# A change to a kernel

A Trainium2 kernel in raw Bass. Each change is traced through the code before it is run; then its result is given, and at the end why.

## The inputs

The reference program's inputs, by name, type and shape:

~~~text
x: float32 [8, 128, 256]
ctx_2048: float32 [8, 128, 256]
L0_attn_Wq: float32 [256, 256]
L0_attn_Wk: float32 [256, 256]
L0_attn_Wv: float32 [256, 256]
L0_attn_Wo: float32 [256, 256]
L0_xattn_ssm_kernel: float32 [16, 256]
L0_xattn_D: float32 [16]
L0_ffn_gate_W_packed: int32 [2048, 128]
L0_ffn_gate_scales: float32 [2048, 8]
L0_ffn_up_W_packed: int32 [2048, 128]
L0_ffn_up_scales: float32 [2048, 8]
L0_ffn_down_W_packed: int32 [256, 1024]
L0_ffn_down_scales: float32 [256, 64]
~~~

## The kernel

This version passes the check below. Parts that the changes do not touch are left out, as marked.

~~~python
from contextlib import ExitStack
import concourse.bass as bass
from concourse import mybir
F32, F16, BF16, I32 = mybir.dt.float32, mybir.dt.float16, mybir.dt.bfloat16, mybir.dt.int32
F8, U8 = mybir.dt.float8e4, mybir.dt.uint8
ACT = mybir.ActivationFunctionType
ALU = mybir.AluOpType
AX = mybir.AxisListType
P = 128
B = 8
D = 256
CHUNKS = D // P
H = 16
DH = D // H
HD = 8
NPAIR = 5
NUNIQ = 36
NSLOT = 8
DIAG = 11
YROW = 52
MLP = 2048
STEPS = MLP // D
UNITS = STEPS * 4
RW = 4
HALF = 512
EPS = 1e-5
SCALE = 1.0 / 128 ** 0.5
NEG = -1.0e30
W_GAIN = 16.0
MAX_GAIN = 8.0
DECODE_GAIN = 2.0 ** 6 * W_GAIN
UP_SCALE = 1.0 / W_GAIN
def build(nc, x_d, ctx_d, wqkv_d, wo_d, ker_d, skip_d, gu_scale_d, down_scale_d, codes_d, out_d):
    scr = nc.dram_tensor("qk_scratch", (2, 2, 2, DH, H, HALF), F16, kind="Internal").ap()
    kscr = nc.dram_tensor("kscr", (H, 384, 2), F16, kind="Internal").ap()
    ctx = ExitStack()
    with ctx:
        def sb(name, shape, dt=F32):
            return ctx.enter_context(nc.sbuf_tensor(name, shape, dt))
        def sem(name):
            return ctx.enter_context(nc.semaphore(name))
        def view(ap, dims, offset=0):
            return bass.AP(ap.tensor, ap.offset + offset, [list(ap.ap[0])] + [list(d) for d in dims])
        X = sb("X", [P, B, D])
        XN = sb("XN", [P, B, D])
        xTh = sb("xTh", [P, CHUNKS, B * P], F16)
        xTl = sb("xTl", [P, CHUNKS, B * P], F16)
        w16 = sb("w16", [P, 2, CHUNKS, 3, D], F16)
        wqkvh, wqkvl = w16[:, 0], w16[:, 1]
        W32 = w16[:, :, :, :, :].rearrange("p a b c d -> p (a b c d)").bitcast(F32).rearrange("p (n w) -> p n w", n=2)
        wo = sb("wo", [P, CHUNKS, D])
        Ys = sb("Ys", [P, H, 2, B, YROW])
        arena = sb("arena", [P, 9728])
        kx = arena[:, 0:3072].rearrange("p (m b h i) -> p m b h i", m=2, b=B, h=H)
        KVR = 4
        KV = arena[:, 3072:5632].bitcast(F16).rearrange("p (r m s n) -> p r m s n", r=KVR, m=2, s=2)
        T = arena[:, 5632:9728].bitcast(F16).rearrange("p (h l s) -> p h l s", h=H, s=2)
        KPR = 2
        kvp = sb("kvp", [P, KPR, 2, 320])
        taps = sb("taps", [H, 384])
        taps16 = sb("taps16", [H, 384, 2], F16)
        Z = arena[:, 0:4096].rearrange("p (r n) -> p r n", r=2)
        spare = XN[:, :, :].rearrange("p b d -> p (b d)")
        xh32 = xTh[:, :, :].rearrange("p c t -> p (c t)").bitcast(F32)
        xl32 = xTl[:, :, :].rearrange("p c t -> p (c t)").bitcast(F32)
        SOON = 2
        def codes(j):
            return (spare[:, 0:768] if j < SOON else arena[:, 5632 + 768 * (j % 2):6400 + 768 * (j % 2)]).bitcast(I32)
        def scales(j):
            return spare[:, 768:1536] if j < SOON else arena[:, 7168 + 768 * (j % 2):7936 + 768 * (j % 2)]
        def bits(j):
            return (xh32[:, 0:384] if j < SOON else arena[:, 8704:9088]).bitcast(I32)
        def bits2(j):
            return (xl32[:, 0:768] if j < SOON else arena[:, 4608:5376]).bitcast(I32)
# ... lines 75 to 80 left out
        QK = sb("QK", [P, 2, 2, H // 2, HALF], F16)
        late = QK[:, 0].rearrange("p a b c -> p (a b c)").bitcast(F32)
        VR = 4
        val = late[:, 0:2048].rearrange("p (r t) -> p r t", r=VR)
        IR = 4
# ... lines 86 to 88 left out
        PR = 4
        PT = sb("PT", [P, PR, 4, P])
# ... lines 91 to 102 left out
        R = sb("R", [P, 2, 2 * H, HD])
# ... lines 104 to 123 left out
        psum = ctx.enter_context(nc.psum_tensor("bank", [P, 8, 512], F32))
# ... lines 125 to 129 left out
        s_toep = [sem(f"s_toep{g}") for g in range(2)]
# ... lines 131 to 146 left out
        s_kscr = sem("s_kscr")
        s_kv = [sem("s_kv0"), sem("s_kv1")]
        s_kvh = sem("s_kvh")
        s_kvl = [sem("s_kvl0"), sem("s_kvl1")]
        s_y, s_ys = [sem(f"s_y{c}") for c in range(2)], [sem(f"s_ys{c}") for c in range(2)]
# ... lines 152 to 174 left out
        s_ilv = sem("s_ilv")
        s_fin, s_out = sem("s_fin"), sem("s_out")
        block = ctx.enter_context(nc.Block())
        CONV_EARLY = 8
        EARLY = 4
        DECODE_AHEAD = 7
        WARM = (13, 2, 1)
        ORDER = ([(j, n, g) for g in range(2) for j in range(EARLY) for n in range(2)]
                 + [(j, n, g) for j in range(EARLY, STEPS) for n in range(2) for g in range(2)])
        last_of = {j: u for u, (j, _, _) in enumerate(ORDER)}
        def late_decode(u, at):
            j, rest = divmod(u - at + DECODE_AHEAD, 4)
            return [j] if rest == 0 and EARLY <= j < STEPS else []
        def lo_done(u):
            return (s_ilv, u + 1) if u < 2 * EARLY - 1 else (s_il, u - 2 * EARLY + 2)
        def conv_bank(h, lc):
            return bank[2 + (2 * h + lc) % 4] if h < CONV_EARLY else bank[6 + lc]
        def head_group(g):
            return g % 2, [4 * (g // 2) + j for j in range(4)]
        def load_codes(q, j):
            r = j % 2
            if j == 0:
                q.wait_ge(s_xt, 4)
            if j == SOON:
                for lc in range(2):
                    q.wait_ge(s_y[lc], H)
            before = j - 1 if j < SOON else j - 2
            if before >= 0:
                q.wait_ge(s_w32, 2 * (before + 1))
            q.dma_start(codes(j), codes_d[j]).then_inc(s_code[r], 16)
            q.dma_start(scales(j)[:, 0:512], bass.AP(
                gu_scale_d.tensor, gu_scale_d.offset + j * 8 * 512,
                [[512, 8], [0, 16], [1, 512]])).then_inc(s_code[r], 16)
            q.dma_start(scales(j)[:, 512:768], bass.AP(
                down_scale_d.tensor, down_scale_d.offset + j * 8 * D,
                [[D, 8], [0, 16], [1, D]])).then_inc(s_code[r], 16)
        @block.sync
        def _(sp):
            def load_x(pr, n):
                sp.dma_start(X[:, 2 * pr:2 * pr + 2 * n, :],
                             x_d[2 * pr:2 * pr + 2 * n].rearrange("b t d -> t b d")).then_inc(s_x[pr], 16)
            def load_w(w):
                sp.dma_start(wqkv32[:, :, w, :],
                             wqkv_d[w].rearrange("(c p) n -> p c n", p=P)).then_inc(s_w[w], 16)
            def load_ctx(m):
                sp.dma_start(kx[:, m], ctx_d[m]).then_inc(s_ctx[m], 16)
            def load_skip():
                sp.dma_start(taps[:, :], ker_d).then_inc(s_skip, 16)
                sp.dma_start(skip[:, :], bass.AP(skip_d.tensor, skip_d.offset,
                                                 [[1, H], [1, 1]])).then_inc(s_skip, 16)
            def store_taps():
                sp.wait_ge(s_tap, 3)
                sp.dma_start(kscr, taps16[:, :, :]).then_inc(s_kscr, 16)
            def load_toeplitz(g):
                sp.wait_ge(s_kscr, 16)
                sp.dma_start(T[:, 8 * g:8 * g + 8, :, :].rearrange("p h l s -> p h (l s)"),
                             bass.AP(kscr.tensor, kscr.offset + 2 + 8 * g * 768,
                                     [[2, P], [768, 8], [1, 2 * D]])).then_inc(s_toep[g], 16)
            def load_wo():
                sp.dma_start(wo[:, :, :], wo_d.rearrange("(c p) n -> p c n", p=P)).then_inc(s_w[3], 16)
            def fill_minus():
                sp.wait_ge(s_const, 2)
                for g in range(2):
                    for par in range(2):
                        sp.dma_start(QK[64 * par + 48:64 * par + 50, g, 1],
                                     view(minus, [[0, H // 2], [1, HALF]])).then_inc(s_minus, 16)
            def store_qk(g, k, m):
                sp.wait_ge(s_qkl, 4 * g + 2 * k + m + 1)
                for part in range(2):
                    sp.dma_start(scr[g, k, part, :, 8 * m:8 * m + 8],
                                 nat[g][k][:, m, part, :]).then_inc(s_scr[2 * g + k], 16)
            def pack_qk(g, k):
                sp.wait_ge(s_scr[2 * g + k], 64)
                for par in range(2):
                    for first, parts, row in ((0, 2, 0), (0, 1, 32)) if k == 0 else ((0, 1, 0), (0, 2, 16)):
                        src = scr[g, k, first:first + parts, :, par::2].rearrange("s d h t -> (s d) h t")
                        rows = 64 * par + row
                        sp.dma_start(QK[rows:rows + 16 * parts, g, k, :, :],
                                     src).then_inc(s_pack[g][k], 16)
            def max_rows(b):
                sp.wait_ge(s_mt, b + 1)
                for par in range(2):
                    rows = 64 * par + 48
                    sp.dma_start(QK[rows:rows + 2, b // 4, 0, :, P * (b % 4):P * (b % 4) + P],
                                 mT[H * par:H * par + H, b % 2, :]).then_inc(s_rows[b % 2], 16)
            def early_codes(j):
                load_codes(sp, j)
# ... lines 262 to 295 left out
            early_codes(3)
            max_rows(5)
            max_rows(6)
            max_rows(7)
            for j in range(EARLY, STEPS):
                load_codes(sp, j)
            for b in range(0, B, 2):
                sp.wait_ge(s_fin, b + 2)
                sp.dma_start(out_d[b:b + 2].rearrange("b t d -> t b d"), XN[:, b:b + 2, :]).then_inc(s_out, 16)
            sp.wait_ge(s_out, 16 * B // 2)
        @block.gpsimd
        def _(pool):
            g_ = nc.gpsimd
            z = [0]
            def own(ins):
                z[0] += 1
                ins.then_inc(s_zero, 1)
                pool.wait_ge(s_zero, z[0])
            own(g_.memset(ident[:, :], 0.0))
            g_.affine_select(out=ident[:, :], in_=ident[:, :], compare_op=ALU.not_equal, fill=1.0, base=0,
# ... lines 316 to 319 left out
            def rstds(ln, n0, n):
                if ln == 0:
                    own(g_.tensor_scalar(veps[:, n0:n0 + n], mv[:, n0:n0 + n, 1], EPS, None, ALU.add))
                    g_.tensor_tensor(rstd[:, n0:n0 + n], veps[:, n0:n0 + n], nhalf[:, n0:n0 + n],
                                     ALU.pow).then_inc(s_rstd[ln], n)
                else:
                    own(g_.tensor_tensor(rstd[:, n0:n0 + n], veps[:, n0:n0 + n], nhalf[:, n0:n0 + n], ALU.pow))
                    g_.tensor_scalar(shift[:, n0:n0 + 1], mv[:, n0:n0 + 1, 0], rstd[:, n0:n0 + 1], -1.0,
                                     ALU.mult, ALU.mult).then_inc(s_rstd[ln], 1)
            def rstd_x(n0, n):
                pool.wait_ge(s_mv[0], n0 + n)
                rstds(0, n0, n)
            def make_ones():
                g_.memset(vaug[:, :, :, DH:DH + 1], 1.0).then_inc(s_const, 1)
# ... lines 334 to 338 left out
            for m, keep, base in ((above, ALU.is_ge, 0), (below, ALU.is_ge, -1)):
                sign = 1 if m is above else -1
                own(g_.memset(m[:, :], 0.0))
                for rows in half:
                    own(g_.affine_select(out=m[rows, :], in_=m[rows, :], compare_op=keep, fill=NEG, base=base,
                                         pattern=[[-sign, 65]], channel_multiplier=sign))
            own(g_.memset(identb[:, :], 0.0))
            g_.affine_select(out=identb[:, :], in_=identb[:, :], compare_op=ALU.not_equal, fill=1.0, base=0,
                             pattern=[[-1, P]], channel_multiplier=1).then_inc(s_const, 1)
            def products(h):
                m = 1
                if h >= KPR:
                    pool.wait_ge(s_kvl[1], h - KPR + 1)
                a = kx[:, m, :, h, :]
                g_.tensor_tensor(
                    view(kvp[:, h % KPR, m, :], [[40, B], [8, NPAIR], [1, HD]]),
                    view(a, [[12 * H, B], [0, NPAIR], [1, HD]]),
                    view(a, [[12 * H, B], [1, NPAIR], [1, HD]]), ALU.mult).then_inc(s_kv[1], 1)
            def kv_lo(h):
                pool.wait_ge(s_kvh, h + 1)
                g_.tensor_tensor(KV[:, h % KVR, 1, 1, :], kvp[:, h % KPR, 1, :], KV[:, h % KVR, 1, 0, :],
                                 ALU.subtract).then_inc(s_kvl[1], 1)
            pool.wait_ge(s_ctx[1], 16)
            for h in range(KPR):
                products(h)
            own(g_.memset(later[:, :], 1.0))
# ... lines 365 to 372 left out
            def max_pieces(b):
                r = b % 2
                pool.wait_ge(s_mhi, b + 1)
                hi = view(mp[:, r], [[16, 2], [4, 2], [1, 4]])
                lo = view(mp[:, r], [[16, 2], [4, 2], [1, 4]], 8)
                by_half = [[4, 2], [8, 2], [1, 4]]
                g_.tensor_tensor(lo, view(ms[:, r], by_half), hi, ALU.subtract).then_inc(s_mch, 1)
            def conv_products(b, lc):
                r = b % 2
                if lc == 0:
                    pool.wait_ge(s_qx, b + 1)
                    if b >= 2:
                        pool.wait_ge(s_r, 2 * (b - 1))
                if b == 0:
                    pool.wait_ge(s_wrap, 8)
                rows, convolved, q = 1024 * lc, YROW * (B * lc + b), 16 * H * lc
                every = [2 * B * YROW, H]
                g_.tensor_tensor(view(Z[:, r], [[64, H], [1, NPAIR], [NSLOT, HD]], rows),
                                 view(Ys[:, 0, 0], [every, [DIAG, NPAIR], [1, HD]], convolved),
                                 view(qx[:, r], [[16, H], [1, NPAIR], [1, HD]], q), ALU.mult).then_inc(s_z, 1)
                g_.tensor_tensor(view(Z[:, r], [[64, H], [1, 3], [NSLOT, HD]], rows + NPAIR),
                                 view(Ys[:, 0, 0], [every, [DIAG - 1, 3], [1, HD]], convolved + DIAG - 1),
                                 view(qx[:, r], [[16, H], [-1, 3], [1, HD]], q + 7), ALU.mult).then_inc(s_z, 1)
            def decode_scale(j, nib):
                if nib == 0:
                    pool.wait_ge(s_bits, 5 * j + 5)
                    pool.wait_ge(s_code[j % 2], 48 * (j // 2 + 1))
                    if j == 0:
                        pool.wait_ge(s_v, B)
                    else:
                        pool.wait_ge(s_ffl, j)
                g_.tensor_tensor(W32[:, nib, :], bits(j)[:, 192 * nib:192 * nib + 192].bitcast(F8),
                                 scales(j), ALU.mult).then_inc(s_w32, 1)
            def act_lo(u):
                pool.wait_ge(s_ih, u + 1)
                if u >= IR:
                    pool.wait_ge(s_down, u - IR + 1)
                g_.tensor_tensor(il[:, u % IR], val[:, u % VR], ih[:, u % IR], ALU.subtract).then_inc(s_il, 1)
            def rstd_cross(b):
                pool.wait_ge(s_veps[1], b + 1)
                rstds(1, b, 1)
            def rstd_ffn(b):
                pool.wait_ge(s_veps[2], b + 1)
                rstds(2, b, 1)
            kv_lo(0)
            products(2)
            kv_lo(1)
            products(3)
            kv_lo(2)
            products(4)
            kv_lo(3)
            products(5)
            kv_lo(4)
            products(6)
            kv_lo(5)
            products(7)
            kv_lo(6)
            products(8)
            kv_lo(7)
            products(9)
            kv_lo(8)
            products(10)
            kv_lo(9)
            products(11)
            kv_lo(10)
            products(12)
            max_pieces(0)
            kv_lo(11)
            products(13)
# ... lines 442 to 500 left out
        def _(sc):
            s_ = nc.scalar
            def weight_hi(w):
                sc.wait_ge(s_w[w], 16)
                s_.activation(wqkvh[:, :, w, :], wqkv32[:, :, w, :], ACT.Copy).then_inc(s_wh, 1)
            def x_hi(pr):
                sc.wait_ge(s_xt, pr + 1)
                s_.activation(xTh[:, :, 256 * pr:256 * pr + 256].rearrange("p c (b t) -> p b c t", b=2),
                              bank[pr % 2][:, :].rearrange("p (b c t) -> p b c t", b=2, c=2),
                              ACT.Copy).then_inc(s_xth, 1)
            def q_hi(g, n):
                sc.wait_ge(s_qk, 4 * g + n + 1)
                s_.activation(nat[g][n // 2][:, n % 2, 0, :], bank[2 + n][:, :],
                              ACT.Copy).then_inc(s_qkh, 1)
            def v_out(b):
                sc.wait_ge(s_v, b + 1)
                s_.activation(vaug[:, b, :, 0:DH],
                              bank[6 + b % 2][:, 0:D].rearrange("p (h d) -> p h d", h=H),
                              ACT.Copy).then_inc(s_vs, 1)
            def kv_hi(h):
                for m in range(2):
                    sc.wait_ge(s_kv[m], h + 1)
                    if h >= KVR:
                        sc.wait_ge(s_y[m], h - KVR + 1)
                s_.activation(KV[:, h % KVR, :, 0, :], kvp[:, h % KPR, :, :], ACT.Copy).then_inc(s_kvh, 1)
            def conv_out(h, lc):
                sc.wait_ge(s_y[lc], h + 1)
                s_.activation(view(Ys[:, h, lc], [[YROW, B], [DIAG, NPAIR], [1, HD]]),
                              conv_bank(h, lc)[:, 0:320].rearrange("p (b d m) -> p b d m", b=B, d=NPAIR),
                              ACT.Copy).then_inc(s_ys[lc], 1)
            def wrap_round(g):
                for lc in range(2):
                    sc.wait_ge(s_ys[lc], 4 * g + 4)
                rows = Ys[:, 4 * g, 0]
                every = [YROW, 4 * 2 * B]
                s_.activation(view(rows, [every, [1, 4]], 4 * DIAG + 4), view(rows, [every, [1, 4]], 4 * DIAG),
                              ACT.Copy).then_inc(s_wrap, 1)
                s_.activation(view(rows, [every, [DIAG, 3], [1, 3]], HD),
                              view(rows, [every, [DIAG, 3], [1, 3]], DIAG + 5), ACT.Copy).then_inc(s_wrap, 1)
            def max_hi(b):
                sc.wait_ge(s_ms, b + 1)
                if b >= 2:
                    sc.wait_ge(s_mpt, b - 1)
                s_.activation(view(mp[:, b % 2], [[16, 2], [4, 2], [1, 4]]),
                              view(ms[:, b % 2], [[4, 2], [8, 2], [1, 4]]), ACT.Copy).then_inc(s_mhi, 1)
                exp_max(b)
            def exp_max(b):
                sc.wait_ge(s_ms, b + 1)
                if b >= 4:
                    sc.wait_ge(s_och, 4 * (b - 4) + 1)
                s_.activation(em[:, b % 4, :], ms[:, b % 2], ACT.Exp, scale=-SCALE * MAX_GAIN).then_inc(s_em, 1)
            def probs(b, p):
                n = 2 * b + p
                sc.wait_ge(s_stt, n + 1)
                if n >= 2:
                    sc.wait_ge(s_pv, 2 * (n - 1))
                s_.activation(PT[:, 2 * (n % 2):2 * (n % 2) + 2].rearrange("p g h t -> p g (h t)"), psum[:, 2:4, :],
                              ACT.Exp, scale=SCALE).then_inc(s_exp, 1)
            def pv_out(b):
                sc.wait_ge(s_pv, 4 * b + 4)
                if b >= 2:
                    sc.wait_ge(s_tok, b - 1)
                else:
                    sc.wait_ge(s_scr[3], 64)
                s_.activation(pvs[:, b % 2, :], bank[4 + b % 2][:, :], ACT.Copy).then_inc(s_pvs, 1)
            def w_hi_step(j):
                sc.wait_ge(s_w32, 2 * (j + 1))
                if j == 0:
                    for n in range(3):
                        sc.wait_ge(s_scr[n], 64)
                if j == 2:
                    sc.wait_ge(s_wl, 3)
                if j >= RW:
                    sc.wait_ge(s_down, last_of[j - RW] + 1)
                s_.activation(Wh[j % RW], W32[:, :, :], ACT.Copy, scale=DECODE_GAIN).then_inc(s_ffh, 1)
            def act_hi(u):
                sc.wait_ge(s_act, u + 1)
                if u >= IR:
                    sc.wait_ge(s_down, u - IR + 1)
                s_.activation(ih[:, u % IR], val[:, u % VR], ACT.Copy).then_inc(s_ih, 1)
            def gate_gelu(u):
                if u == 0:
                    sc.wait_ge(s_s, 2 * B)
                    sc.wait_ge(s_stt, 2 * B)
                sc.wait_ge(s_g, u + 1)
                if u >= VR:
                    sc.wait_ge(*lo_done(u - VR))
                s_.activation(val[:, u % VR], bank[2 * (u % 2)][:, :], ACT.Gelu_apprx_tanh,
                              scale=1.0 / W_GAIN).then_inc(s_gel, 1)
            def ln_eps(ln, b):
                sc.wait_ge(s_mv[ln], b + 1)
                s_.activation(veps[:, b:b + 1], mv[:, b, 1:2], ACT.Identity, bias=eps[:, 0:1]).then_inc(s_veps[ln], 1)
            def ln_apply(ln, b):
                sc.wait_ge(s_x1 if ln == 1 else s_x2, b + 1)
                sc.wait_ge(s_rstd[ln], b + 1)
                if ln == 1 and b == 0:
                    sc.wait_ge(s_w32, 2 * SOON)
                s_.activation(XN[:, b, :], X[:, b, :], ACT.Identity, bias=shift[:, b:b + 1],
                              scale=rstd[:, b:b + 1]).then_inc(s_xn[ln], 1)
            def take_heads(b):
                sc.wait_ge(s_ot, b + 1)
                if b >= 2:
                    sc.wait_ge(s_proj, b - 1)
                s_.activation(oT[:, b % 2], bank[7][:, 0:D].rearrange("p (c t) -> p c t", c=2),
                              ACT.Copy).then_inc(s_ott, 1)
            def take_out(b):
                sc.wait_ge(s_proj, b + 1)
                s_.activation(X[:, b, :], bank[7][:, 0:D], ACT.Copy).then_inc(s_x1, 1)
            def take_max(b):
                sc.wait_ge(s_mpt, b + 1)
                if b >= 2:
                    sc.wait_ge(s_rows[b % 2], 32 * (b // 2))
                s_.activation(mT[:, b % 2, :], bank[7][0:2 * H, 0:P],
                              ACT.Copy).then_inc(s_mt, 1)
            def take_query(b):
                sc.wait_ge(s_qt, b + 1)
                if b >= 2:
                    sc.wait_ge(s_z, 4 * (b - 2) + 4)
                s_.activation(view(qx[:, b % 2], [[16, 2 * H], [HD, 2], [1, HD]]),
                              view(bank[6][:, :], [[HD, 2 * H], [0, 2], [1, HD]]),
                              ACT.Copy).then_inc(s_qx, 1)
            def take_ffn(b):
                sc.wait_ge(s_yt, b + 1)
                s_.activation(xTh[:, :, P * b:P * b + P],
                              bank[7][:, 0:D].rearrange("p (c t) -> p c t", c=2),
                              ACT.Copy).then_inc(s_yth, 1)
            def decode_hi(j):
                w_hi_step(j)
# ... lines 629 to 633 left out
            q_hi(0, 0)
            q_hi(0, 1)
            q_hi(0, 2)
            x_hi(2)
            x_hi(3)
            v_out(0)
            kv_hi(0)
            q_hi(0, 3)
            q_hi(1, 0)
            kv_hi(1)
            q_hi(1, 1)
            kv_hi(2)
            v_out(1)
            q_hi(1, 2)
            q_hi(1, 3)
            v_out(2)
            kv_hi(3)
            v_out(3)
            v_out(4)
            conv_out(0, 0)
            kv_hi(4)
            conv_out(0, 1)
            conv_out(1, 0)
            kv_hi(5)
            conv_out(1, 1)
            conv_out(2, 0)
            kv_hi(6)
            v_out(5)
            conv_out(2, 1)
            kv_hi(7)
            conv_out(3, 0)
            conv_out(3, 1)
            wrap_round(0)
            conv_out(4, 0)
            kv_hi(8)
            conv_out(4, 1)
            v_out(6)
            conv_out(5, 0)
            v_out(7)
            conv_out(5, 1)
            kv_hi(9)
            conv_out(6, 0)
            conv_out(6, 1)
            conv_out(7, 0)
            kv_hi(10)
            conv_out(7, 1)
            wrap_round(1)
            max_hi(0)
            conv_out(8, 0)
            conv_out(8, 1)
            kv_hi(11)
            take_max(0)
            kv_hi(12)
            conv_out(9, 0)
            conv_out(9, 1)
# ... lines 689 to 826 left out
            for u in range(2 * EARLY, UNITS):
                gate_gelu(u)
                act_hi(u - 1)
                for j in late_decode(u, 3):
                    w_hi_step(j)
            act_hi(UNITS - 1)
        @block.vector
        def _(ve):
            v_ = nc.vector
            def ln_stats(ln, b):
                v_.bn_stats(out=stats[:, b, :], in_=X[:, b, :]).then_inc(s_st[ln], 1)
                ve.wait_ge(s_st[ln], b + 1)
                v_.bn_aggr(out=mv[:, b, :], in_=stats[:, b, :]).then_inc(s_mv[ln], 1)
            def stats_x(b):
                if b in (0, 2, 4):
                    ve.wait_ge(s_x[b // 2], 16)
                ln_stats(0, b)
            def apply_x(b):
                ln_apply(0, b, 2 * (b // 2) + 2 if b < 4 else B)
            def ln_apply(ln, b, n):
                ve.wait_ge(s_rstd[ln], n)
                v_.tensor_scalar(XN[:, b, :], X[:, b, :], mv[:, b, 0:1], rstd[:, b:b + 1],
                                 ALU.subtract, ALU.mult).then_inc(s_xn[ln], 1)
            def x_lo(pr):
                ve.wait_ge(s_xth, pr + 1)
                v_.tensor_tensor(xTl[:, :, 256 * pr:256 * pr + 256].rearrange("p c (b t) -> p b c t", b=2),
                                 bank[pr % 2][:, :].rearrange("p (b c t) -> p b c t", b=2, c=2),
                                 xTh[:, :, 256 * pr:256 * pr + 256].rearrange("p c (b t) -> p b c t", b=2),
                                 ALU.subtract).then_inc(s_xtl, 1)
            def weight_lo(w):
                ve.wait_ge(s_wh, w + 1)
                v_.tensor_tensor(wqkvl[:, :, w, :], wqkv32[:, :, w, :], wqkvh[:, :, w, :],
                                 ALU.subtract).then_inc(s_wl, 1)
            def q_lo(g, n):
                ve.wait_ge(s_qkh, 4 * g + n + 1)
                v_.tensor_tensor(nat[g][n // 2][:, n % 2, 1, :], bank[2 + n][:, :],
                                 nat[g][n // 2][:, n % 2, 0, :], ALU.subtract).then_inc(s_qkl, 1)
            def products(h):
                if h == 0:
                    ve.wait_ge(s_ctx[0], 16)
                if h >= KPR:
                    ve.wait_ge(s_kvl[0], h - KPR + 1)
                a = kx[:, 0, :, h, :]
                v_.tensor_tensor(view(kvp[:, h % KPR, 0, :], [[40, B], [8, NPAIR], [1, HD]]),
                                 view(a, [[12 * H, B], [0, NPAIR], [1, HD]]),
                                 view(a, [[12 * H, B], [1, NPAIR], [1, HD]]), ALU.mult).then_inc(s_kv[0], 1)
            def kv_lo(h):
                ve.wait_ge(s_kvh, h + 1)
                v_.tensor_tensor(KV[:, h % KVR, 0, 1, :], kvp[:, h % KPR, 0, :], KV[:, h % KVR, 0, 0, :],
                                 ALU.subtract).then_inc(s_kvl[0], 1)
            def split_taps():
                ve.wait_ge(s_skip, 32)
                v_.tensor_tensor(taps[:, 128:129], taps[:, 128:129], skip[:, :], ALU.add).then_inc(s_tap, 1)
                ve.wait_ge(s_tap, 1)
                v_.tensor_copy(out=taps16[:, :, 0], in_=taps[:, :]).then_inc(s_tap, 1)
                ve.wait_ge(s_tap, 2)
                v_.tensor_tensor(taps16[:, :, 1], taps[:, :], taps16[:, :, 0], ALU.subtract).then_inc(s_tap, 1)
            def pair_max(b, p):
                n = 2 * b + p
                if p == 0 and b >= 2:
                    ve.wait_ge(s_mch, b - 1)
                ve.wait_ge(s_s, n + 1)
                v_.tensor_reduce(mx[:, b % 2, 8 * p:8 * p + 8],
                                 psum[:, 0:2, :].rearrange("p g (h t) -> p (g h) t", h=4),
                                 AX.X, ALU.max).then_inc(s_max, 1)
                if p == 1:
                    ve.wait_ge(s_max, n + 1)
                    if b == 0:
                        ve.wait_ge(s_const, 6)
                    if b >= 2:
                        ve.wait_ge(s_em, b - 1)
                    v_.tensor_scalar(ms[:, b % 2], mx[:, b % 2], guard[:, 0:1], 1.0 / MAX_GAIN,
                                     ALU.max, ALU.mult).then_inc(s_ms, 1)
# ... lines 900 to 927 left out
            def codes_join(j):
                t = bits2(j)
                v_.tensor_scalar(t[:, 0:192], t[:, 192:384], 4, None,
                                 ALU.logical_shift_left).then_inc(s_bits, 1)
                ve.wait_ge(s_bits, 5 * j + 4)
                if j >= 1:
                    ve.wait_ge(s_w32, 2 * j)
                v_.scalar_tensor_tensor(out=bits(j), in0=t[:, 0:384], scalar=-0x7F7F7F80, in1=t[:, 384:768],
                                        op0=ALU.bitwise_and, op1=ALU.bitwise_or).then_inc(s_bits, 1)
            def w_lo(j):
                ve.wait_ge(s_ffh, j + 1)
                v_.scalar_tensor_tensor(out=Wl[j % RW].rearrange("p a b -> p (a b)"),
                                        in0=W32[:, :, :].rearrange("p a b -> p (a b)"), scalar=DECODE_GAIN,
                                        in1=Wh[j % RW].rearrange("p a b -> p (a b)"),
                                        op0=ALU.mult, op1=ALU.subtract).then_inc(s_ffl, 1)
            def sum_slots(b, half):
                ve.wait_ge(s_z, 4 * b + 2 * half + 2)
                if half == 0 and b >= 2:
                    ve.wait_ge(s_rt, b - 1)
                v_.tensor_reduce(R[:, b % 2, H * half:H * half + H],
                                 view(Z[:, b % 2], [[NSLOT, H * HD], [1, NSLOT]], 1024 * half),
                                 AX.X, ALU.add).then_inc(s_r, 1)
            def gate_up(u):
                ve.wait_ge(s_gel, u + 1)
                ve.wait_ge(s_u, u + 1)
                v_.scalar_tensor_tensor(out=val[:, u % VR], in0=bank[2 * (u % 2) + 1][:, :], scalar=UP_SCALE,
                                        in1=val[:, u % VR], op0=ALU.mult, op1=ALU.mult).then_inc(s_act, 1)
            def act_lo(u):
                ve.wait_ge(s_ih, u + 1)
                if u >= IR:
                    ve.wait_ge(s_down, u - IR + 1)
                v_.tensor_tensor(il[:, u % IR], val[:, u % VR], ih[:, u % IR], ALU.subtract).then_inc(s_ilv, 1)
            def stats_ffn(b):
                ve.wait_ge(s_rt, b + 1)
                v_.tensor_tensor(X[:, b, :], X[:, b, :], bank[6][:, 0:D], ALU.add).then_inc(s_x2, 1)
                ve.wait_ge(s_x2, b + 1)
                ln_stats(2, b)
            def stats_cross(b):
                ve.wait_ge(s_x1, b + 1)
                ln_stats(1, b)
            def ffn_lo(b):
                ve.wait_ge(s_yth, b + 1)
                v_.tensor_tensor(xTl[:, :, P * b:P * b + P],
                                 bank[7][:, 0:D].rearrange("p (c t) -> p c t", c=2),
                                 xTh[:, :, P * b:P * b + P], ALU.subtract).then_inc(s_ytl, 1)
            def decode_codes(j):
                codes_split(j)
                codes_join(j)
# ... lines 976 to 997 left out
            apply_x(6)
            apply_x(7)
            q_lo(0, 1)
            x_lo(2)
            x_lo(3)
            q_lo(0, 2)
            kv_lo(0)
            products(1)
            q_lo(0, 3)
            products(2)
            kv_lo(1)
            q_lo(1, 0)
            q_lo(1, 1)
            kv_lo(2)
            q_lo(1, 2)
            products(3)
            q_lo(1, 3)
            products(4)
            kv_lo(3)
            products(5)
            kv_lo(4)
            products(6)
            kv_lo(5)
            products(7)
            kv_lo(6)
            products(8)
            kv_lo(7)
            products(9)
            kv_lo(8)
            pair_max(0, 0)
            products(10)
            kv_lo(9)
            pair_max(0, 1)
            products(11)
            pair_max(1, 0)
            kv_lo(10)
            products(12)
            kv_lo(11)
# ... lines 1036 to 1137 left out
            for b in range(B):
                if b in (0, 4, 6):
                    ve.wait_ge(s_down, UNITS - 1 + b // 4 + b // 6)
                v_.scalar_tensor_tensor(out=XN[:, b, :], in0=bank[4 + b // 2][:, D * (b % 2):D * (b % 2) + D],
                                        scalar=1.0 / W_GAIN, in1=X[:, b, :],
                                        op0=ALU.mult, op1=ALU.add).then_inc(s_fin, 1)
        @block.tensor
        def _(pe):
# ... lines 1146 to 1148 left out
            def keep_busy(n):
                for i in range(n):
                    mmul(bank[6 + i % 2][:, 256:256 + P], ident[:, :], ident[:, :], start=True, stop=True)
            def transpose_x(pr):
                if pr < 2:
                    keep_busy(WARM[pr])
                for b in (2 * pr, 2 * pr + 1):
                    pe.wait_ge(s_xn[0], b + 1)
                    if pr >= 2 and b % 2 == 0:
                        pe.wait_ge(s_xtl, pr - 1)
                    for c in range(2):
                        last = t_.transpose(bank[pr % 2][:, 256 * (b % 2) + P * c:256 * (b % 2) + P * c + P],
                                            XN[:, b, P * c:P * c + P], ident[:, :])
                last.then_inc(s_xt, 1)
            def three(out, ah, al, bh, bl, chunks):
                n = 0
                for c in chunks:
                    for a, w in ((ah, bh), (ah, bl), (al, bh)):
                        ins = mmul(out, a(c), w(c), start=(n == 0), stop=(n == 3 * len(chunks) - 1))
                        n += 1
                return ins
            def project_qk(n, t0, t1):
                k, m = n // 2, n % 2
                return three(bank[2 + n][:, t0 % HALF:t0 % HALF + t1 - t0],
                             lambda c: wqkvh[:, c, k, P * m:P * m + P], lambda c: wqkvl[:, c, k, P * m:P * m + P],
                             lambda c: xTh[:, c, t0:t1], lambda c: xTl[:, c, t0:t1], range(2))
            def qk_pair(n, pr):
                if pr == 0:
                    if n == 0:
                        keep_busy(WARM[2])
                    pe.wait_ge(s_xtl, 1)
                    pe.wait_ge(s_wl, n // 2 + 1)
                    project_qk(n, 0, 256)
                else:
                    pe.wait_ge(s_xtl, 2)
                    project_qk(n, 256, 512).then_inc(s_qk, 1)
            def qk_half(n):
                pe.wait_ge(s_xtl, 4)
                pe.wait_ge(s_qkl, n + 1)
                project_qk(n, HALF, 2 * HALF).then_inc(s_qk, 1)
            def project_v(b):
                pe.wait_ge(s_xtl, b // 2 + 1)
                if b == 0:
                    pe.wait_ge(s_wl, 3)
                if b >= 2:
                    pe.wait_ge(s_vs, b - 1)
                three(bank[6 + b % 2][:, 0:D],
                      lambda c: xTh[:, c, P * b:P * b + P], lambda c: xTl[:, c, P * b:P * b + P],
                      lambda c: wqkvh[:, c, 2, :], lambda c: wqkvl[:, c, 2, :], range(2)).then_inc(s_v, 1)
            reader = {6: (s_vs, B), 7: (s_vs, B)}
            def take(n, last_reader, count):
                pe.wait_ge(*reader[n])
                reader[n] = (last_reader, count)
            def convolve(h, lc):
                if h == 0 and lc == 0:
                    pe.wait_ge(s_qkl, 8)
                if h >= CONV_EARLY:
                    take(6 + lc, s_ys[lc], h + 1)
                elif h >= 2:
                    pe.wait_ge(s_ys[lc], h - 1)
                out = view(conv_bank(h, lc)[:, 0:320], [[40, B], [1, NUNIQ]])
                def kv(m, r):
                    return view(KV[:, h % KVR, m, r, :], [[40, B], [1, NUNIQ]])
                if lc == 0:
                    if h % 8 == 0:
                        pe.wait_ge(s_toep[h // 8], 16)
                    pe.wait_ge(s_kvl[0], h + 1)
                    for n, (s, r) in enumerate(((0, 0), (1, 0), (0, 1))):
                        last = mmul(out, T[:, h, 0:P, s], kv(0, r), start=(n == 0), stop=(n == 2))
                    last.then_inc(s_y[0], 1)
                else:
                    pe.wait_ge(s_kvl[0], h + 1)
                    for n, (s, r) in enumerate(((0, 0), (1, 0), (0, 1))):
                        mmul(out, T[:, h, P:2 * P, s], kv(0, r), start=(n == 0), stop=False)
                    pe.wait_ge(s_kvl[1], h + 1)
                    for n, (s, r) in enumerate(((0, 0), (1, 0), (0, 1))):
                        last = mmul(out, T[:, h, 0:P, s], kv(1, r), start=False, stop=(n == 2))
                    last.then_inc(s_y[1], 1)
            half = [slice(0, 64), slice(64, P)]
            def fill_masked(banks, transposed):
                dark, first = (half[1], 0) if transposed else (half[0], 64)
                for par in range(2):
                    rows = half[par]
                    mmul(view(banks[par][dark, :], [[P, 4], [1, 64]], first), identb[rows, rows],
                         view(above[rows, :], [[0, 4], [0, 64]], 64), start=True, stop=True, skip_group_check=True)
            def quadrants(banks, transposed, rows_used, b, p):
                mine, other = (1, 0) if transposed else (0, 1)
                batch = P * (b % 4)
                for j in range(4):
# ... lines 1238 to 1254 left out
            def scores(b, p):
                n = 2 * b + p
                if n == 0:
                    pe.wait_ge(s_xtl, 4)
                    pe.wait_ge(s_const, 4)
                    fill_masked(bank[0:2], False)
                else:
                    pe.wait_ge(s_max, n)
                quadrants(bank[0:2], False, 48, b, p).then_inc(s_s, 1)
            def scores_t(b, p):
                n = 2 * b + p
                if n == 0:
                    for lc in range(2):
                        pe.wait_ge(s_ys[lc], CONV_EARLY)
                    pe.wait_ge(s_minus, 64)
                    fill_masked(bank[2:4], True)
                else:
                    pe.wait_ge(s_exp, n)
                quadrants(bank[2:4], True, 50, b, p).then_inc(s_stt, 1)
            def attend(b, g):
                n = 4 * b + g
# ... lines 1276 to 1286 left out
            def gate_and_up(u):
# ... lines 1288 to 1294 left out
                for w, (out, signal) in enumerate(((bank[2 * (u % 2)], s_g), (bank[2 * (u % 2) + 1], s_u))):
                    if u >= 2:
                        pe.wait_ge(s_gel if w == 0 else s_act, u - 1)
                    col = slice(256 * w + P * nib, 256 * w + P * nib + P)
                    three(out[:, :],
# ... lines 1300 to 1326 left out
            def row_scores(b, p):
                if p == 0 and b % 4 == 0:
                    for k in range(2):
                        pe.wait_ge(s_pack[b // 4][k], 64)
                scores(b, p)
            def key_scores(b, p):
                if p == 0:
                    pe.wait_ge(s_rows[b % 2], 32 * (b // 2 + 1))
                scores_t(b, p)
            def add_cross(b):
                take(6, s_x2, b + 1)
                pe.wait_ge(s_r, 2 * b + 2)
                for c in range(2):
                    last = t_.transpose(bank[6][:, P * c:P * c + P],
                                        R[:, b % 2, H * c:H * c + H, :].rearrange("p h i -> p (h i)"), ident[:, :])
                last.then_inc(s_rt, 1)
            def turn_heads(b):
                take(7, s_ott, b + 1)
                pe.wait_ge(s_och, 4 * b + 4)
                for c in range(2):
                    last = t_.transpose(bank[7][:, P * c:P * c + P], o_sb[:, b % 2, P * c:P * c + P],
                                        ident[:, :])
                last.then_inc(s_ot, 1)
            def turn_max(b):
                take(7, s_mt, b + 1)
                pe.wait_ge(s_mch, b + 1)
                mmul(bank[7][0:2 * H, 0:P], mp[:, b % 2, :], identh[:, :], start=True, stop=True).then_inc(s_mpt, 1)
            def turn_query(b):
                take(6, s_qx, b + 1)
                pe.wait_ge(s_xn[1], b + 1)
                for c in range(2):
                    last = t_.transpose(bank[6][:, P * c:P * c + P], XN[:, b, P * c:P * c + P], ident[:, :])
                last.then_inc(s_qt, 1)
            def turn_values(b):
                pe.wait_ge(s_pvs, b + 1)
                for g in range(4):
                    last = t_.transpose(bank[4 + b % 2][:, P * g:P * g + P], pvs[:, b % 2, P * g:P * g + P],
                                        ident[:, :])
                last.then_inc(s_tok, 1)
                take(6, s_och, 4 * b + 1)
                mmul(bank[6][:, 0:272], later[:, :], vaug[:, b, :, :],
                     start=True, stop=True).then_inc(s_suf, 1)
            def project_out(b):
                take(7, s_x1, b + 1)
                pe.wait_ge(s_ott, b + 1)
                if b == 0:
                    pe.wait_ge(s_w[3], 16)
                mmul(bank[7][:, 0:D], ident[:, :], X[:, b, :], start=True, stop=False)
                for c in range(2):
                    last = mmul(bank[7][:, 0:D], oT[:, b % 2, c, :], wo[:, c, :], start=False, stop=(c == 1))
                last.then_inc(s_proj, 1)
            def turn_ffn(b):
                take(7, s_ytl, b + 1)
                pe.wait_ge(s_xn[2], b + 1)
                for c in range(2):
                    last = t_.transpose(bank[7][:, P * c:P * c + P], XN[:, b, c::2], ident[:, :])
                last.then_inc(s_yt, 1)
# ... lines 1384 to 1578 left out
def kernel(x, ctx_2048, L0_attn_Wq, L0_attn_Wk, L0_attn_Wv, L0_attn_Wo, L0_xattn_ssm_kernel, L0_xattn_D,
# ... lines 1580 to 1584 left out
    def arr(a):
        return np.asarray(a)
    def regroup(a, axis):
        a = arr(a)
        a = np.moveaxis(a, axis, 0)
        a = a.reshape(2, 4, 2, DH, D).transpose(0, 2, 1, 3, 4).reshape(D, D)
        return np.moveaxis(a, 0, axis)
    keys = arr(ctx_2048).transpose(2, 0, 1).reshape(2, P, B, H, HD)[:, ::-1]
    keys = np.concatenate([keys, keys[..., :4]], axis=-1)
    def dims_first(a):
        return arr(a).reshape(D, 2, H // 2, DH).transpose(0, 1, 3, 2).reshape(D, D)
# ... lines 1596 to 1599 left out
    def by_step(rows):
        k = rows.shape[1]
        return rows.reshape(STEPS, P, 2, k).transpose(0, 3, 2, 1).reshape(STEPS, k, 2 * P)
# ... lines 1603 to 1611 left out
    for name, a in named:
        a = np.ascontiguousarray(a)
        arrays[f"in_{name}"] = a
        args.append(nc.dram_tensor(f"in_{name}", a.shape, mybir.dt.from_np(a.dtype), kind="ExternalInput").ap())
    out = nc.dram_tensor("out", (B, P, D), F32, kind="ExternalOutput").ap()
# ... lines 1617 to 1620 left out
~~~

## The check

Each version is built for the chip and then run in the instruction-level simulator with its race detector on. The run must end, and the outputs must be finite and agree with the reference within bounds. A version can fail by a data race, a semaphore race, a deadlock, NaN or inf, wrong values, a read of memory that it has not written, or a refusal by the build. The simulator fills memory that was never written with NaN and refuses most reads of bytes that still belong to an earlier tile.

## Change 1, to the kernel above

~~~diff
--- before.py
+++ after.py
@@ -15,6 +15,7 @@
 HD = 8
 NPAIR = 5
 NUNIQ = 36
+WIDE = 10
 NSLOT = 8
 DIAG = 11
 YROW = 52
@@ -55,6 +56,7 @@
         KVR = 4
         KV = arena[:, 3072:5632].bitcast(F16).rearrange("p (r m s n) -> p r m s n", r=KVR, m=2, s=2)
         T = arena[:, 5632:9728].bitcast(F16).rearrange("p (h l s) -> p h l s", h=H, s=2)
+        T32 = arena[:, 5632:9728].rearrange("p (h l) -> p h l", h=H)
         KPR = 2
         kvp = sb("kvp", [P, KPR, 2, 320])
         taps = sb("taps", [H, 384])
@@ -224,9 +226,11 @@
                                                  [[1, H], [1, 1]])).then_inc(s_skip, 16)
             def store_taps():
                 sp.wait_ge(s_tap, 3)
-                sp.dma_start(kscr, taps16[:, :, :]).then_inc(s_kscr, 16)
+                sp.dma_start(kscr[WIDE:H], taps16[WIDE:H, :, :]).then_inc(s_kscr, 16)
+                sp.dma_start(kscr[0:WIDE], taps[0:WIDE, :].bitcast(F16).rearrange(
+                    "p (l s) -> p l s", s=2)).then_inc(s_kscr, 16)
             def load_toeplitz(g):
-                sp.wait_ge(s_kscr, 16)
+                sp.wait_ge(s_kscr, 32)
                 sp.dma_start(T[:, 8 * g:8 * g + 8, :, :].rearrange("p h l s -> p h (l s)"),
                              bass.AP(kscr.tensor, kscr.offset + 2 + 8 * g * 768,
                                      [[2, P], [768, 8], [1, 2 * D]])).then_inc(s_toep[g], 16)
@@ -299,10 +303,10 @@
             max_rows(7)
             for j in range(EARLY, STEPS):
                 load_codes(sp, j)
-            for b in range(0, B, 2):
-                sp.wait_ge(s_fin, b + 2)
-                sp.dma_start(out_d[b:b + 2].rearrange("b t d -> t b d"), XN[:, b:b + 2, :]).then_inc(s_out, 16)
-            sp.wait_ge(s_out, 16 * B // 2)
+            for b, n in ((0, 2), (2, 2), (4, 2), (6, 1)):
+                sp.wait_ge(s_fin, b + n)
+                sp.dma_start(out_d[b:b + n].rearrange("b t d -> t b d"), XN[:, b:b + n, :]).then_inc(s_out, 16)
+            sp.wait_ge(s_out, 16 * 5)
         @block.gpsimd
         def _(pool):
             g_ = nc.gpsimd
@@ -347,15 +351,17 @@
                              pattern=[[-1, P]], channel_multiplier=1).then_inc(s_const, 1)
             def products(h):
                 m = 1
-                if h >= KPR:
-                    pool.wait_ge(s_kvl[1], h - KPR + 1)
+                if h >= KPR + WIDE:
+                    pool.wait_ge(s_kvl[1], h - KPR - WIDE + 1)
+                elif h >= KPR:
+                    pool.wait_ge(s_y[1], h - KPR + 1)
                 a = kx[:, m, :, h, :]
                 g_.tensor_tensor(
                     view(kvp[:, h % KPR, m, :], [[40, B], [8, NPAIR], [1, HD]]),
                     view(a, [[12 * H, B], [0, NPAIR], [1, HD]]),
                     view(a, [[12 * H, B], [1, NPAIR], [1, HD]]), ALU.mult).then_inc(s_kv[1], 1)
             def kv_lo(h):
-                pool.wait_ge(s_kvh, h + 1)
+                pool.wait_ge(s_kvh, h - WIDE + 1)
                 g_.tensor_tensor(KV[:, h % KVR, 1, 1, :], kvp[:, h % KPR, 1, :], KV[:, h % KVR, 1, 0, :],
                                  ALU.subtract).then_inc(s_kvl[1], 1)
             pool.wait_ge(s_ctx[1], 16)
@@ -414,25 +420,15 @@
             def rstd_ffn(b):
                 pool.wait_ge(s_veps[2], b + 1)
                 rstds(2, b, 1)
-            kv_lo(0)
             products(2)
-            kv_lo(1)
             products(3)
-            kv_lo(2)
             products(4)
-            kv_lo(3)
             products(5)
-            kv_lo(4)
             products(6)
-            kv_lo(5)
             products(7)
-            kv_lo(6)
             products(8)
-            kv_lo(7)
             products(9)
-            kv_lo(8)
             products(10)
-            kv_lo(9)
             products(11)
             kv_lo(10)
             products(12)
@@ -520,7 +516,7 @@
             def kv_hi(h):
                 for m in range(2):
                     sc.wait_ge(s_kv[m], h + 1)
-                    if h >= KVR:
+                    if h >= KVR + WIDE:
                         sc.wait_ge(s_y[m], h - KVR + 1)
                 s_.activation(KV[:, h % KVR, :, 0, :], kvp[:, h % KPR, :, :], ACT.Copy).then_inc(s_kvh, 1)
             def conv_out(h, lc):
@@ -637,41 +633,31 @@
             x_hi(2)
             x_hi(3)
             v_out(0)
-            kv_hi(0)
             q_hi(0, 3)
             q_hi(1, 0)
-            kv_hi(1)
             q_hi(1, 1)
-            kv_hi(2)
             v_out(1)
             q_hi(1, 2)
             q_hi(1, 3)
             v_out(2)
-            kv_hi(3)
             v_out(3)
             v_out(4)
             conv_out(0, 0)
-            kv_hi(4)
             conv_out(0, 1)
             conv_out(1, 0)
-            kv_hi(5)
             conv_out(1, 1)
             conv_out(2, 0)
-            kv_hi(6)
             v_out(5)
             conv_out(2, 1)
-            kv_hi(7)
             conv_out(3, 0)
             conv_out(3, 1)
             wrap_round(0)
             conv_out(4, 0)
-            kv_hi(8)
             conv_out(4, 1)
             v_out(6)
             conv_out(5, 0)
             v_out(7)
             conv_out(5, 1)
-            kv_hi(9)
             conv_out(6, 0)
             conv_out(6, 1)
             conv_out(7, 0)
@@ -830,6 +816,8 @@
                 for j in late_decode(u, 3):
                     w_hi_step(j)
             act_hi(UNITS - 1)
+            sc.wait_ge(s_fin, B)
+            sc.dma_start(out_d[B - 1], XN[:, B - 1, :]).then_inc(s_out, 16)
         @block.vector
         def _(ve):
             v_ = nc.vector
@@ -864,14 +852,17 @@
             def products(h):
                 if h == 0:
                     ve.wait_ge(s_ctx[0], 16)
-                if h >= KPR:
-                    ve.wait_ge(s_kvl[0], h - KPR + 1)
+                if h >= KPR + WIDE:
+                    ve.wait_ge(s_kvl[0], h - KPR - WIDE + 1)
+                elif h >= KPR:
+                    for lc in range(2):
+                        ve.wait_ge(s_y[lc], h - KPR + 1)
                 a = kx[:, 0, :, h, :]
                 v_.tensor_tensor(view(kvp[:, h % KPR, 0, :], [[40, B], [8, NPAIR], [1, HD]]),
                                  view(a, [[12 * H, B], [0, NPAIR], [1, HD]]),
                                  view(a, [[12 * H, B], [1, NPAIR], [1, HD]]), ALU.mult).then_inc(s_kv[0], 1)
             def kv_lo(h):
-                ve.wait_ge(s_kvh, h + 1)
+                ve.wait_ge(s_kvh, h - WIDE + 1)
                 v_.tensor_tensor(KV[:, h % KVR, 0, 1, :], kvp[:, h % KPR, 0, :], KV[:, h % KVR, 0, 0, :],
                                  ALU.subtract).then_inc(s_kvl[0], 1)
             def split_taps():
@@ -1001,32 +992,22 @@
             x_lo(2)
             x_lo(3)
             q_lo(0, 2)
-            kv_lo(0)
             products(1)
             q_lo(0, 3)
             products(2)
-            kv_lo(1)
             q_lo(1, 0)
             q_lo(1, 1)
-            kv_lo(2)
             q_lo(1, 2)
             products(3)
             q_lo(1, 3)
             products(4)
-            kv_lo(3)
             products(5)
-            kv_lo(4)
             products(6)
-            kv_lo(5)
             products(7)
-            kv_lo(6)
             products(8)
-            kv_lo(7)
             products(9)
-            kv_lo(8)
             pair_max(0, 0)
             products(10)
-            kv_lo(9)
             pair_max(0, 1)
             products(11)
             pair_max(1, 0)
@@ -1209,18 +1190,28 @@
                 out = view(conv_bank(h, lc)[:, 0:320], [[40, B], [1, NUNIQ]])
                 def kv(m, r):
                     return view(KV[:, h % KVR, m, r, :], [[40, B], [1, NUNIQ]])
+                def wide(m):
+                    return view(kvp[:, h % KPR, m, :], [[40, B], [1, NUNIQ]])
+                if lc == 0 and h % 8 == 0:
+                    pe.wait_ge(s_toep[h // 8], 16)
+                if h < WIDE:
+                    pe.wait_ge(s_kv[0], h + 1)
+                    if lc == 0:
+                        mmul(out, T32[:, h, 0:P], wide(0), start=True, stop=True).then_inc(s_y[0], 1)
+                    else:
+                        mmul(out, T32[:, h, P:2 * P], wide(0), start=True, stop=False)
+                        pe.wait_ge(s_kv[1], h + 1)
+                        mmul(out, T32[:, h, 0:P], wide(1), start=False, stop=True).then_inc(s_y[1], 1)
+                    return
+                pe.wait_ge(s_kvl[0], h - WIDE + 1)
                 if lc == 0:
-                    if h % 8 == 0:
-                        pe.wait_ge(s_toep[h // 8], 16)
-                    pe.wait_ge(s_kvl[0], h + 1)
                     for n, (s, r) in enumerate(((0, 0), (1, 0), (0, 1))):
                         last = mmul(out, T[:, h, 0:P, s], kv(0, r), start=(n == 0), stop=(n == 2))
                     last.then_inc(s_y[0], 1)
                 else:
-                    pe.wait_ge(s_kvl[0], h + 1)
                     for n, (s, r) in enumerate(((0, 0), (1, 0), (0, 1))):
                         mmul(out, T[:, h, P:2 * P, s], kv(0, r), start=(n == 0), stop=False)
-                    pe.wait_ge(s_kvl[1], h + 1)
+                    pe.wait_ge(s_kvl[1], h - WIDE + 1)
                     for n, (s, r) in enumerate(((0, 0), (1, 0), (0, 1))):
                         last = mmul(out, T[:, h, 0:P, s], kv(1, r), start=False, stop=(n == 2))
                     last.then_inc(s_y[1], 1)
~~~

### Trace

1. The diff in order.
 - `WIDE = 10` is new. `T32` is an fp32 view of the bytes of `T`, arena 5632:9728.
 - `store_taps` becomes two DMAs into `kscr`: rows 10..15 from `taps16`, and rows 0..9 from `taps` bitcast to F16. `load_toeplitz` waits for 32.
 - The output loop on sync becomes (0,2), (2,2), (4,2), (6,1), with a final wait for 80 on `s_out`.
 - Pool `products` waits on `s_y[1]` for h = 2..11 and on a shifted `s_kvl[1]` from h = 12. Pool `kv_lo` waits on a shifted `s_kvh`, and calls 0..9 go.
 - Scalar `kv_hi` has its `s_y` wait from h = 14, and calls 0..9 go. Scalar also gains a DMA of the last output batch.
 - Vector `products` waits on both `s_y` for h = 2..11. Its `kv_lo` is shifted, and calls 0..9 go.
 - Tensor `convolve` uses fp32 operands straight from `kvp` and `T32` for h < 10, and shifted counts after that.

2. Taps. Is the fp32 row laid out like the F16 pair row? `taps` is [16, 384] fp32. Bitcast, a row is 768 F16, split as (384, 2), which matches `kscr[0:10]`. The load starts at `kscr.offset + 2`, which is one fp32, and steps 2 per partition, so `T32[p, h, l]` = taps[h, 1 + p + l]. For h >= 10 the pairs are still hi and lo. The view `(h l)` gives 16 × 256 = 4096 words, the size of the arena slice.

3. `s_kscr`: two DMAs of 16 each make 32, and the only wait shown is for the full 32, so no partial sum can meet it. `sp.wait_ge(s_tap, 3)` precedes both, so the vector's add into `taps` and its split are complete.

4. Output. Sync issues four DMAs and scalar one: 5 × 16 = 80. Scalar waits `s_fin` >= 8 before reading batch 7, and sync waits for 7 before reading batch 6. The shapes for batch 7 are [128, 256] on both sides. The only wait needs every increment. It closes.

5. Fp32 operands. `wide(m)` is [128] × [[40, 8], [1, 36]] = 288 columns, within one bank, and `T32[:, h, 0:P]` is 128 stationary columns. Both are fp32 in SBUF, as in `keep_busy` with `ident`. Every `kvp` word is written by `products`: 8 × 5 × 8 = 320. The accumulation in lc = 1 starts with `start=True` and ends with `stop=True` in its own bank.

6. Shifted counters. `s_kvh` now starts at `kv_hi(10)`, so `kv_lo(10)` waits for 1, `kv_lo(11)` for 2 and `kv_lo(15)` for 6. `products(12)` reuses slot 0 of `kvp` after `s_kvl` >= 1, that is `kv_lo(10)`, which itself follows `kv_hi(10)`. `convolve(10, lc)` waits `s_kvl[0]` >= 1. `kv_hi(14)` writes `KV` slot 2, last used by h = 10, and waits `s_y` >= 11. These agree.

7. The new reuse waits for `kvp`. For h = 2, slot 0 was read by `convolve(0, 0)` and `convolve(0, 1)`. Vector waits for both `s_y` >= 1, and pool, whose half only lc = 1 reads, waits for `s_y[1]` >= 1. That protects the bytes. For h = 11 the counts are 10, which is the convolution of h = 9. The overwrite is ordered. The remaining question is whether each wait can be met at its place on the queue.

8. Vector queue after the change: `q_lo(0, 1)`, `x_lo(2)`, `x_lo(3)`, `q_lo(0, 2)`, `products(1)`, `q_lo(0, 3)`, `products(2)`, `q_lo(1, 0)`, `q_lo(1, 1)`, `q_lo(1, 2)`, `products(3)`, `q_lo(1, 3)`. At `products(2)` the branch `elif h >= KPR` runs `ve.wait_ge(s_y[lc], 1)` for lc = 0 and 1. Who gives `s_y[0]` its first increment?

9. In `convolve`, lc = 0 and h = 0 give `mmul(out, T32[:, h, 0:P], wide(0), ...).then_inc(s_y[0], 1)`. The lines above the changed part stay: `if h == 0 and lc == 0: pe.wait_ge(s_qkl, 8)`. The reason for that wait is visible: `conv_bank(0, 0)` is bank 2, and the q and k projections use `bank[2 + n]`, which `q_lo` still reads.

10. Who raises `s_qkl` to 8? Each `q_lo(g, n)` adds 1, and there are 2 × 4 = 8 of them. `q_lo(1, n)` waits `s_qkh` >= 5 + n. Before `products(2)` the vector has issued at most `q_lo(0, 0)` to `q_lo(0, 3)`, which makes 4. The other four, `q_lo(1, 0)` to `q_lo(1, 3)`, are printed after it.

11. Can another path break the ring? The wait is on the vector's own stream, which is in order; the Trainium skill states that each engine has one instruction stream and that VectorE's queue is strict FIFO, so `q_lo(1, 0)` cannot pass the waiting `products(2)`. Earlier `convolve` calls cannot exist, since h = 0 is the first to pass, and a later h on the tensor queue follows it. `store_qk` and `qk_half` only wait on `s_qkl`. So `s_y[0]` stays 0, `s_qkl` stays at 4, and vector and tensor each wait for the other.

12. Did the old order have this? There `products(2)` waited `s_kvl[0]` >= 1, from `kv_lo(0)` three lines up on the same queue, fed by `kv_hi(0)` on scalar, none of which depends on `s_qkl` reaching 8. The removed wait was what made the early `products` legal ahead of the `q_lo(1, *)` calls. The same ring would recur at `products(3)` ahead of `q_lo(1, 3)`.

13. Other queues. Pool's `products(2)` waits `s_y[1]` >= 1 and stalls behind the same ring. Scalar stalls at `conv_out(0, 0)` at the latest. The order of the calls on tensor is not printed, but the gate lies inside `convolve(0, 0)` itself, so no order of calls in which head 0 comes first avoids it.

14. Weighing. The taps layout, the output split, the fp32 operands and the shifted counts hold. The ring is certain on every schedule: vector `products(2)` needs `convolve(0, 0)` and `convolve(0, 1)`; `convolve(0, 0)` needs `s_qkl` >= 8; four of those eight increments sit behind `products(2)` on the vector queue. No output is written before it, so the forecast is a deadlock, met first.

Verdict before the run: it deadlocks (chance of passing: 2 in 100).

### Result

The version produced NaN or inf.

~~~text
NonfiniteError: taps has 79 nan elements, 1.0286458333333333%
~~~

## Trying a fix

The percentage belongs to the tensor read: 79 of 7680 elements, and 7680 is 10 × 768, the F16 elements of `taps[0:WIDE, :].bitcast(F16)`. Halves of finite fp32 words can be F16 NaN patterns, so the new second DMA in `store_taps` fails; `load_toeplitz` would repeat that through F16. Here both are to carry fp32 words. A finite hi/lo F16 pair cannot form a nonfinite fp32: that would need the upper half's exponent all ones. Behind this stands the ring of steps 8 to 11. Its repair must supply storage, since merely moving `products(2)` leaves `kv_hi(11)` before `take_max(0)` needing `convolve(9, 1)`, whose bank 7 likely waits for `take_max(0)`. The idle `KV` slots match `kvp` slots word for word, so they hold heads 2 to 9.

~~~diff
--- before.py
+++ after.py
@@ -34,5 +34,5 @@
 def build(nc, x_d, ctx_d, wqkv_d, wo_d, ker_d, skip_d, gu_scale_d, down_scale_d, codes_d, out_d):
     scr = nc.dram_tensor("qk_scratch", (2, 2, 2, DH, H, HALF), F16, kind="Internal").ap()
-    kscr = nc.dram_tensor("kscr", (H, 384, 2), F16, kind="Internal").ap()
+    kscr = nc.dram_tensor("kscr", (H, 384), F32, kind="Internal").ap()
     ctx = ExitStack()
     with ctx:
@@ -60,4 +60,7 @@
         KPR = 2
         kvp = sb("kvp", [P, KPR, 2, 320])
+        KV32 = arena[:, 3072:5632].rearrange("p (r m n) -> p r m n", r=KVR, m=2)
+        def pairs(h, m):
+            return KV32[:, h % KVR, m, :] if KPR <= h < WIDE else kvp[:, h % KPR, m, :]
         taps = sb("taps", [H, 384])
         taps16 = sb("taps16", [H, 384, 2], F16)
@@ -227,12 +230,12 @@
             def store_taps():
                 sp.wait_ge(s_tap, 3)
-                sp.dma_start(kscr[WIDE:H], taps16[WIDE:H, :, :]).then_inc(s_kscr, 16)
-                sp.dma_start(kscr[0:WIDE], taps[0:WIDE, :].bitcast(F16).rearrange(
-                    "p (l s) -> p l s", s=2)).then_inc(s_kscr, 16)
+                sp.dma_start(kscr[WIDE:H, :], taps16[WIDE:H, :, :].rearrange(
+                    "p l s -> p (l s)").bitcast(F32)).then_inc(s_kscr, 16)
+                sp.dma_start(kscr[0:WIDE, :], taps[0:WIDE, :]).then_inc(s_kscr, 16)
             def load_toeplitz(g):
                 sp.wait_ge(s_kscr, 32)
-                sp.dma_start(T[:, 8 * g:8 * g + 8, :, :].rearrange("p h l s -> p h (l s)"),
-                             bass.AP(kscr.tensor, kscr.offset + 2 + 8 * g * 768,
-                                     [[2, P], [768, 8], [1, 2 * D]])).then_inc(s_toep[g], 16)
+                sp.dma_start(T32[:, 8 * g:8 * g + 8, :],
+                             bass.AP(kscr.tensor, kscr.offset + 1 + 8 * g * 384,
+                                     [[1, P], [384, 8], [1, D]])).then_inc(s_toep[g], 16)
             def load_wo():
                 sp.dma_start(wo[:, :, :], wo_d.rearrange("(c p) n -> p c n", p=P)).then_inc(s_w[3], 16)
@@ -354,9 +357,9 @@
                 if h >= KPR + WIDE:
                     pool.wait_ge(s_kvl[1], h - KPR - WIDE + 1)
-                elif h >= KPR:
-                    pool.wait_ge(s_y[1], h - KPR + 1)
+                elif KPR + KVR <= h < WIDE:
+                    pool.wait_ge(s_y[1], h - KVR + 1)
                 a = kx[:, m, :, h, :]
                 g_.tensor_tensor(
-                    view(kvp[:, h % KPR, m, :], [[40, B], [8, NPAIR], [1, HD]]),
+                    view(pairs(h, m), [[40, B], [8, NPAIR], [1, HD]]),
                     view(a, [[12 * H, B], [0, NPAIR], [1, HD]]),
                     view(a, [[12 * H, B], [1, NPAIR], [1, HD]]), ALU.mult).then_inc(s_kv[1], 1)
@@ -517,5 +520,5 @@
                 for m in range(2):
                     sc.wait_ge(s_kv[m], h + 1)
-                    if h >= KVR + WIDE:
+                    if h >= KVR:
                         sc.wait_ge(s_y[m], h - KVR + 1)
                 s_.activation(KV[:, h % KVR, :, 0, :], kvp[:, h % KPR, :, :], ACT.Copy).then_inc(s_kvh, 1)
@@ -855,9 +858,9 @@
                 if h >= KPR + WIDE:
                     ve.wait_ge(s_kvl[0], h - KPR - WIDE + 1)
-                elif h >= KPR:
+                elif KPR + KVR <= h < WIDE:
                     for lc in range(2):
-                        ve.wait_ge(s_y[lc], h - KPR + 1)
+                        ve.wait_ge(s_y[lc], h - KVR + 1)
                 a = kx[:, 0, :, h, :]
-                v_.tensor_tensor(view(kvp[:, h % KPR, 0, :], [[40, B], [8, NPAIR], [1, HD]]),
+                v_.tensor_tensor(view(pairs(h, 0), [[40, B], [8, NPAIR], [1, HD]]),
                                  view(a, [[12 * H, B], [0, NPAIR], [1, HD]]),
                                  view(a, [[12 * H, B], [1, NPAIR], [1, HD]]), ALU.mult).then_inc(s_kv[0], 1)
@@ -1192,5 +1195,5 @@
                     return view(KV[:, h % KVR, m, r, :], [[40, B], [1, NUNIQ]])
                 def wide(m):
-                    return view(kvp[:, h % KPR, m, :], [[40, B], [1, NUNIQ]])
+                    return view(pairs(h, m), [[40, B], [1, NUNIQ]])
                 if lc == 0 and h % 8 == 0:
                     pe.wait_ge(s_toep[h // 8], 16)
~~~

Every tap transfer now sees finite fp32 words with unchanged bytes. `products(2)` to `products(5)` need no wait; heads 6 to 9 wait for the convolution four heads earlier, after `q_lo(1, 3)`. Heads 10 and 11 reuse `kvp` slots already released through those waits. `kv_hi(10)` waits for `s_y` >= 7 before overwriting head 6. The risks are an unprinted early user of the `KV` bytes and the tensor order: `convolve(5, 1)` must precede `scores(0, 1)`. Chance of passing: 77 in 100.

The patched version passed the check.

The run confirms the combined patch: the check passes and the ring is gone. It was not run on a chip, and no hunk was tried alone. For the printed message only the check is quieted, since the same bytes move; the ring is cured by storage. That `load_toeplitz` would fail too was not shown, nor that only added storage can break the ring, and the `kv_hi(11)` argument guesses at left-out tensor calls. Given up: `kv_hi(10)` to `kv_hi(13)` regain waits for `s_y`.

## Why change 1 failed

The rule comes from the message: the simulator tests elements for finiteness in the dtype by which they are accessed. Before the change `taps16` held genuine F16 hi and lo values, so an F16 view suited every row. For this message the repair silences the check: source and destination were both F16, and by the Trainium skill's DMA page a plain copy without a cast moves bytes.

The trace in hindsight. Step 2 is where it fell short. It found that the bitcast row "matches `kscr[0:10]`" and stopped at layout, as if a view with the right bytes were also harmless as values. Asking what an F16 reader sees in the low half of an fp32 would have shown NaN patterns.

Step 14 wrongly ranked the deadlock first, without placing the taps DMA in time. In the passing kernel `kv_lo(4)` on vector needs `kv_hi(4)`, which waits for `s_y` and so for `s_toep[0]`; no `split_taps` call is printed between `apply_x(6)` and there, so it stands earlier. Hence the `s_tap` that `store_taps` waits for is complete ahead of the ring at `products(2)`; the place of `store_taps` on sync is not printed, but the message shows that its DMA was reached.

The ring in steps 8 to 12 holds by the code, but the failing run stopped before it could show. The patched version lacks it: `elif KPR + KVR <= h < WIDE` puts the first vector wait for `s_y` in `products` at `products(6)`, which in the printed call order follows `q_lo(1, 3)`.

To carry over. When a change moves data through a float view of another dtype than the one it was written in, even by a plain DMA, check what the elements look like in that dtype, because this simulator tests them for finiteness; then place that access in time before ranking it behind a deadlock.
